# A change to a kernel

A Trainium2 kernel in raw Bass for eight cores. Each change is traced through the code before it is run; then its result is given, and at the end why.

## The inputs

From the reference program:

~~~python
kernel_name = 'mk_adj_resnorm_d2_adj_256_c4acf1'
~~~

The reference program's inputs, by name, type and shape, before any split over the cores:

~~~text
x: float32 [128, 128, 256]
adj: float32 [128, 128, 128]
L0_gnn_w_se: float32 [3, 256]
L0_gnn_b_se: float32 [3]
L0_gnn_conv1_w: float32 [256, 256, 1]
L0_gnn_bn1_g: float32 [256]
L0_gnn_bn1_b: float32 [256]
L0_gnn_bn1_m: float32 [256]
L0_gnn_bn1_v: float32 [256]
L0_gnn_conv2_w: float32 [256, 256, 17]
L0_gnn_bn2_g: float32 [256]
L0_gnn_bn2_b: float32 [256]
L0_gnn_bn2_m: float32 [256]
L0_gnn_bn2_v: float32 [256]
L0_gnn_w_msg: float32 [256, 256]
L0_gnn_b_msg: float32 [256]
L0_gnn_w_ih: float32 [768, 512]
L0_gnn_b_ih: float32 [768]
L0_gnn_w_hh: float32 [768, 256]
L0_gnn_b_hh: float32 [768]
L1_gnn_weight: float32 [256, 256]
L1_gnn_bias: float32 [256]
~~~

## The kernel

This version passes the check below. Parts that the changes do not touch are left out, as marked.

~~~python
from collections import namedtuple
from contextlib import ExitStack
import concourse.bass as bass
from concourse import mybir
F32 = mybir.dt.float32
F32R = mybir.dt.float32r
ALU = mybir.AluOpType
ACT = mybir.ActivationFunctionType
CORES = 8
BATCH = 128
P = 128
KT = 2
D = KT * P
GB = 4
COLS = GB * P
BATCHES = BATCH // CORES
GROUPS = BATCHES // GB
# ... lines 18 to 22 left out
NODE_WINDOWS = P // OUTS
WINDOW = OUTS + TAPS - 1
FREQS = WINDOW // 2
FREQ_ROWS = 2 * FREQS
ROWS = P
WINDOWS = NODE_WINDOWS * FREQ_ROWS // ROWS
# ... lines 29 to 36 left out
Y_BUFFERS = 3
# ... lines 38 to 46 left out
SE_HALF = P // SE_LINES
W_OUT = D + SE_COLS
# ... lines 49 to 52 left out
def rounded_parts(engine, chain, high, low, value):
# ... lines 54 to 56 left out
    engine.tensor_tensor(low, value, high.bitcast(F32), ALU.subtract).then_inc(sem, 1)
# ... lines 58 to 122 left out
def rows_and_taps(nc, ctx, banks, xT, conv1_wT, bn1, identity, row_dft, taps, tap_dft, weights, spectra, w_seT, se_bias, s_nodes):
    lower = Memory(nc, [(Memory.WORK, Memory.HF)])
    upper = Memory(nc, [(Memory.HF, Memory.KEPT)])
    def sb(name, shape, dt=F32, memory=upper):
        return memory("tr_" + name, shape, dt)
# ... lines 128 to 138 left out
    bias = sb("bn1_shift", [P, W_OUT], F32R)
# ... lines 140 to 165 left out
    s_taps = [[sem(f"taps_loaded_{i}_{n}") for n in range(len(OCHUNKS))] for i in range(2)]
# ... lines 167 to 231 left out
    def gpsimd(pool):
# ... lines 233 to 239 left out
        for n, (to, of, other, op) in enumerate(((3, 3, 4, ALU.add), (3, 3, 5, ALU.pow), (0, 0, 3, ALU.mult),
                                                 (2, 2, 0, ALU.mult), (1, 1, 2, ALU.subtract))):
            pool.tensor_tensor(bn[:, to], bn[:, of], bn[:, other], op).then_inc(s_bn, 1)
            pool.wait_ge(s_bn, n + 1)
        def taps_in_low(q):
            for n, part in enumerate(chunks(q)):
                pool.wait_ge(s_ih, chunks_until(q) + n + 1)
                cut = slice(part[0], part[-1] + 1)
                pool.tensor_tensor(taps_low_in[q % 2][:, cut], taps_in[q % 2][:, cut], taps_high_in[:, cut].bitcast(F32),
                                   ALU.subtract).then_inc(s_il, 1)
        for q in range(PAIRS):
            pool.wait_ge(s_xh, q + 1)
            pool.tensor_tensor(xp[q % 2][1][:], x[q % 2][:], xp[q % 2][0][:].bitcast(F32), ALU.subtract).then_inc(s_xl, 1)
# ... lines 253 to 264 left out
        def h_high(q, batches=range(2)):
# ... lines 266 to 291 left out
    def vector(dve):
        def taps_low(of):
            for g in of:
                dve.wait_ge(s_th, g + 1)
                dve.tensor_tensor(weights_of(1, g), transformed(g), weights_of(0, g).bitcast(F32), ALU.subtract).then_inc(s_tl, 1)
# ... lines 297 to 309 left out
        dve.tensor_copy(bias[:, 0:D], b_bank[:, D:2 * D]).then_inc(s_w, 1)
        dve.wait_ge(s_se_in, 32)
        dve.tensor_copy(bias[:, D:W_OUT], se_raw[:]).then_inc(s_w, 1)
        dve.wait_ge(s_w, 5)
        dve.tensor_tensor(bias[32:64, 0:D], b_bank[32:64, D:2 * D], bias[32:64, 0:D].bitcast(F32), ALU.subtract).then_inc(s_w, 1)
        dve.tensor_tensor(bias[32:64, D:W_OUT], se_raw[32:64, :], bias[32:64, D:W_OUT].bitcast(F32), ALU.subtract).then_inc(s_w, 1)
# ... lines 316 to 327 left out
        def taps_in_high(q, n):
            if n < len(chunks(q)):
# ... lines 330 to 333 left out
                cut = slice(part[0], part[-1] + 1)
                dve.tensor_copy(taps_high_in[:, cut], taps_in[q % 2][:, cut]).then_inc(s_ih, 1)
        def h_low(q, batches=range(2)):
            for b in batches:
# ... lines 338 to 340 left out
                dve.scalar_tensor_tensor(hp[q % 2][1][:, b % 2, :], c_banks[b % 3][:, 0:D], 0.0,
                                         hp[q % 2][0][:, b % 2, :].bitcast(F32), ALU.max, ALU.subtract).then_inc(s_hl, 1)
# ... lines 343 to 360 left out
    def tensor(pe):
        def conv1(q, batches=range(2)):
            i = q % 2
            pe.wait_ge(s_xl, q + 1)
            for b in batches:
                wait(pe, s_hl, 2 * q + b - 2)
                to = c_banks[(2 * q + b) % 3][:, 0:W_OUT]
                n = 0
                for l, r in ((0, 0), (0, 1), (1, 0)):
                    for k in range(KT):
                        nc.tensor.matmul(to, xp[i][l][:, k, b * P:(b + 1) * P], w[r][:, k, :], start=n == 0, stop=False)
                        n += 1
                nc.tensor.matmul(to, ones[:], bias[:], start=False, stop=True).then_inc(s_c, 1)
        def taps_of(q, of):
            for g in of:
# ... lines 376 to 381 left out
                for k in range(KT):
                    rows = slice(k * FREQ_ROWS, (k + 1) * FREQ_ROWS)
                    cut = slice(k * P, (k + 1) * P)
                    high, low = taps_high_in[:, at, cut], taps_low_in[q % 2][:, at, cut]
                    terms = [(taps_in[q][:, at, cut], tdft)] if q < WHOLE_PAIRS else [(high, tdft_parts[0]), (high, tdft_parts[1]), (low, tdft_parts[0])]
                    for n, (l, r) in enumerate(terms):
                        mm = nc.tensor.matmul(transformed(g)[:, rows], l, r[:], start=n == 0, stop=n == len(terms) - 1)
                mm.then_inc(s_tm, 1)
        def dft_of(q, halves=range(KT)):
# ... lines 391 to 394 left out
            for k in halves:
                if q >= 1:
                    pe.wait_ge(s_s, KT * (q - 1) + k + 1)
                for b in range(2):
                    for n, (l, r) in enumerate(((0, 0), (0, 1), (1, 0))):
                        mm = nc.tensor.matmul(f_banks[k][:, b * D:(b + 1) * D],
                                              hp[i][l][:, b, k * P:(k + 1) * P], dft[r][:], start=n == 0, stop=n == 2)
                mm.then_inc(s_f, 1)
        pe.wait_ge(s_pool, 3)
        for _ in range(WARM_UP):
# ... lines 405 to 409 left out
        for n in range(2 * KT):
            mm = nc.tensor.matmul(b_bank[:, n * P:(n + 1) * P], all_ones[:], diag[:, n * P:(n + 1) * P], start=True, stop=True)
        mm.then_inc(s_bc, 1)
# ... lines 413 to 416 left out
        for q in range(PAIRS):
# ... lines 418 to 420 left out
            if q == 0:
# ... lines 422 to 424 left out
                continue
# ... lines 426 to 435 left out
def products_and_layers(nc, weights, spectra, ready, work_space, free, xT, adjT, sources, products_f, out):
    with ExitStack() as ctx:
        memory = Memory(nc, free)
        def sb(name, shape, dt=F32):
            return memory("gl_" + name, shape, dt)
# ... lines 441 to 444 left out
        def pair(name, shape):
            return [sb(f"{name}_{part}", shape, F32R) for part in ("high", "low")]
# ... lines 447 to 452 left out
        norm, norm_high, norm_low = (work_space(f"s_norm{part}", [P, BATCHES]) for part in ("", "_high", "_low"))
        w_msg, w_ih, w_hh, w_1, inv, msgp = ([ready[f"{name}_{part}"] for part in ("high", "low")]
# ... lines 455 to 458 left out
        xp = [[ready[f"x{i}_{part}"] for part in ("high", "low")] for i in range(2)]
# ... lines 460 to 462 left out
        eps = sb("eps", [P, GB])
# ... lines 464 to 477 left out
        moments = sb("moments", [P, 3, GB, 2])
        rstd = sb("rstd", [P, 3, GB])
        shift = sb("shift", [P, 2, GB])
        x2 = sb("x2", [P, GB, D])
        x2b = sb("x2b", [P, GB, D])
        up = pair("u", [P, KT, COLS])
        supp = pair("sup", [P, GB, D])
# ... lines 485 to 490 stand in the diff
        rows = rows_and_taps(nc, ctx, ((work[3], gate_banks[1], gate_banks[0]), (work[2], work[4]), (gate_banks[2], work[0], work[1])),
                             *FIRST_STAGE["tensors"], sources["w_se"], sources["bse"], ready["s_nodes"])
        nmp_banks = [(work[3], work[4]), (work[2], gate_banks[1])]
# ... lines 494 to 506 left out
        def z_parts(g, k):
            if (g, k) != (GROUPS - 1, KT - 1):
                return [(slice(0, COLS), bank_z(g, k)[:])]
            half = COLS // 2
            return [(slice(h * half, (h + 1) * half), bank_[:, 0:half]) for h, bank_ in enumerate((gate_banks[2], gate_banks[1]))]
        def adj_parts(g):
            return [p[:] for p in adjp] if g < GROUPS - 1 else [p[:, 0, :] for p in xcp[GROUPS % 2]]
# ... lines 514 to 517 left out
        def last_rows_bank(b):
            return (work[0], work[1], work[2], gate_banks[1])[b][:, 0:D]
        out_banks = (work[0], work[1])
        def y_rows(g, b):
            return y[:, b, :] if g < GROUPS - 1 else last_rows_bank(b)
        def res_of(g):
            return res[:] if g < GROUPS - 1 else r[:].rearrange("p k (h d) -> p (k h) d", d=D)
        def graph_norm(g):
            return 1 if g < GROUPS - 1 else 2
        def result_parts(g):
            return (range(GB),) if g < GROUPS - 1 else (range(GB // 2), range(GB // 2, GB))
# ... lines 529 to 558 left out
        s_yf_first = [[sem(f"first_spectra_loaded_{j}_{v}") for v in range(WINDOWS)] for j in range(2)]
# ... lines 560 to 562 left out
        S = {}
        for name in ("x_high", "x_low", "yf_high", "yf_low", "xc_sum", "xc", "xc_high", "xc_low", "spread", "e", "a",
                     "a_high", "a_low", "adj_high", "adj_low", "msg_sum", "msg_high", "msg_low", "nmp_part", "nmp_sum", "nmp_high",
                     "nmp_low", "r_tanh", "hn_half", "z_tanh", "rn", "n_in", "n_done", "diff", "zdiff", "nx",
                     "u_done", "stats", "moments", "var", "rstd", "x2", "x2b", "u_high", "u_low",
# ... lines 568 to 574 stand in the diff
        pieces = [("w_msg", slice(0, KT)), ("w_hh", slice(0, 1)), ("w_hh", slice(1, 2))]
        pieces += [("w_ih", slice(k, k + 1)) for k in range(2 * KT)]
        pieces += [("w_1", slice(0, KT))]
        turns = {6: (0,), 7: (1, 2), 8: (3,), 9: (4,), 10: (5,), 11: (7,), 12: (6,)}
        s_load = [sem(f"weights_loaded_{j}") for j in range(len(pieces))]
        split_after = {piece: at for at, piece in enumerate(p for f in sorted(turns) for p in turns[f])}
# ... lines 581 to 586 left out
        def split(piece, which):
            name, part = pieces[piece]
            return ready[f"{name}_{which}"][:, part]
# ... lines 590 to 594 left out
        def low_rows(engine, f, done):
            engine.wait_ge(s_hh, f - 1)
            engine.tensor_tensor(hf[f % 2][1], spectra[:, :, 2 * f:2 * f + 2, :], hf[f % 2][0].bitcast(F32), ALU.subtract).then_inc(done, 1)
        def steps(step):
            for g in range(GROUPS + 2):
                step(g, g % 2, g < GROUPS, g + 1 < GROUPS, 0 <= g - 1 < GROUPS, 0 <= g - 2)
        @block.sync
        def _(sp):
# ... lines 603 to 624 left out
            sp.dma_start(ready["inv_raw"][:], sources["inverse"]).then_inc(s_inv_in, 16)
            to = products_f.rearrange("b w f r o -> (b w) f r o")
            for f in range(FREQS):
# ... lines 628 to 635 left out
                sp.dma_start(to[:, f], yf_out[f % Y_BUFFERS][:]).then_inc(stored[f % Y_BUFFERS], 16)
# ... lines 637 to 647 left out
            def step(g, i, now, ahead, behind, last):
# ... lines 649 to 657 left out
                if last:
                    for batches in (range(GB),) if behind else (range(0, 2), range(2, 3)):
                        cut = slice(batches.start, batches.stop)
                        if g - 2 == GROUPS - 1 and batches.start == 0:
                            sp.wait_ge(S["res_beside"], 2)
                        elif g - 2 == GROUPS - 1:
# ... lines 664 to 666 left out
                        sp.dma_start(out[bass.ts(g - 2, GB)][cut].rearrange("b n d -> n b d"), res_of(g - 2)[:, cut]).then_inc(s_out, 16)
            steps(step)
            sp.wait_ge(s_out, 16 * (GROUPS + 2))
        @block.gpsimd
        def _(pool):
            def spread_lines(m):
                half, cut = (m * GB) // SE_HALF, slice((m * GB) % SE_HALF, (m * GB) % SE_HALF + GB)
                pool.wait_ge(s_turned_in, 1)
                wait(pool, S["pe_dist"], m)
                pool.tensor_tensor(spread[:].rearrange("p (b n) -> p b n", b=GB),
                                   turned[:, 2 + half, :].bitcast(F32).unsqueeze(1).broadcast_to([P, GB, P]),
                                   se_mask[:, cut].unsqueeze(2).broadcast_to([P, GB, P]), ALU.mult).then_inc(S["spread"], 1)
            rows.gpsimd(pool)
            for f in range(2, FREQS):
# ... lines 681 to 695 left out
                if f == 7:
                    pool.wait_ge(s_chain, 5)
                    pool.tensor_tensor(bn_raw[:, 1], bn_raw[:, 1], bn_raw[:, 2], ALU.subtract).then_inc(s_chain, 1)
# ... lines 699 to 711 left out
            pool.memset(eps[:], EPS).then_inc(s_init, 1)
# ... lines 713 to 715 left out
            def step(g, i, now, ahead, behind, last):
                def adj_low():
                    pool.wait_ge(S["adj_high"], g)
                    high, low = adj_parts(g - 1)
                    pool.tensor_tensor(low, adj_o[:], high.bitcast(F32), ALU.subtract).then_inc(S["adj_low"], 1)
# ... lines 721 to 725 left out
                def graph_deviations(m):
                    norm = graph_norm(m)
                    pool.wait_ge(S["ymoments"], GB * (m + 1))
                    pool.tensor_tensor(rstd[:, norm, :], moments[:, norm, :, 1], eps[:], ALU.add).then_inc(S["yvar"], 1)
                    pool.wait_ge(S["yvar"], m + 1)
# ... lines 731 to 736 stand in the diff
                    pool.wait_ge(S["var"], g)
                    pool.tensor_tensor(rstd[:, 0, :], rstd[:, 0, :], minus_half[:], ALU.pow).then_inc(S["rstd"], 1)
                if last and now:
                    graph_deviations(g - 2)
# ... lines 741 to 750 left out
        def _(act):
# ... lines 752 to 790 left out
            def conv_high(m):
                for k in range(KT):
                    act.wait_ge(S["xc_sum"], KT * m + k + 1)
                    act.activation(xc[:, k, :], xc[:, k, :], ACT.Relu, bias=bn_raw[:, 1, k:k + 1]).then_inc(S["xc"], 1)
# ... lines 795 to 799 left out
            for f in range(2):
                to, of = first_rows(0, f)
                act.activation(to, of, ACT.Copy).then_inc(s_hh_first, 1)
            for k in range(KT):
                act.wait_ge(rows.s_f, KT * (PAIRS - 1) + k + 1)
                for b in range(2):
                    to, of = last_pair(0, k)
                    act.activation(to[:, b], of[:, b], ACT.Copy).then_inc(s_hh_first, 1)
# ... lines 808 to 811 left out
            for f in range(FREQS):
# ... lines 813 to 816 left out
                parts = slice(1, 2) if f == 0 else slice(0, 2)
                act.activation(b_copy[f % 2][:, parts], b_banks[f % 2][:, parts], ACT.Copy).then_inc(s_b, 1)
# ... lines 819 to 844 left out
            def step(g, i, now, ahead, behind, last):
                def gate_tanh(k):
# ... lines 847 to 849 left out
                    act.activation(r[:, k, :], bank_r(g, k)[:], ACT.Tanh, bias=bg[:, 0, k:k + 1], scale=0.5).then_inc(S["r_tanh"], 1)
                def hidden_half(k):
                    act.wait_ge(S["pe_hn"], KT * g + k + 1)
                    wait(act, S["rn"], KT * g + k)
                    act.activation(hn[:], gate_banks[1 + k][:], ACT.Identity, bias=bg[:, 3, k:k + 1], scale=0.5).then_inc(S["hn_half"], 1)
                def candidate(k):
# ... lines 856 to 858 left out
                    act.activation(n[:, k, :], r[:, k, :], ACT.Tanh, bias=bg[:, 2, k:k + 1]).then_inc(S["n_done"], 1)
                def u_high(m, k, *parts):
                    for part, (cut, _) in enumerate(z_parts(m, k)):
                        if parts and part not in parts:
                            continue
# ... lines 864 to 869 stand in the diff
                    act.activation(adj_parts(g - 1)[0], adj_o[:], ACT.Copy).then_inc(S["adj_high"], 1)
                def last_adj_high():
                    act.wait_ge(s_adjo, 16 * (g + 1))
                    act.wait_ge(S["pe_z"], KT * g)
                    act.activation(adj_parts(g)[0], adj_o[:], ACT.Copy).then_inc(S["adj_high"], 1)
                def z_tanh(k):
                    if k == 0:
                        wait(act, S["zdiff"], KT * g)
# ... lines 878 to 885 stand in the diff
                        act.activation(supp[0][:, b, :], support_of(g - 1, b), ACT.Identity,
                                       scale=rstd[:, 0, b:b + 1]).then_inc(S["sup_high"], 1)
                def last_rows():
                    act.wait_ge(S["shift"], 1)
# ... lines 890 to 906 stand in the diff
                    gate_tanh(0)
                    hidden_half(0)
                if ahead and g >= 1:
                    x_high(g + 1)
                if behind and now:
                    u_high(g - 1, 1)
# ... lines 913 to 921 left out
                if now and not ahead:
                    adj_high()
                    support_high()
# ... lines 925 to 931 left out
                if ahead and g >= 1:
                    exponentials(g + 1)
                if behind and ahead:
                    adj_high()
# ... lines 936 to 946 stand in the diff
                if now:
                    hidden_half(1)
                    if not ahead:
# ... lines 950 to 954 left out
                if now:
                    u_high(g, 0)
# ... lines 957 to 959 left out
        def _(dve):
            def se_lines(turn):
# ... lines 962 to 969 left out
                if turn == 1:
# ... lines 971 to 973 left out
                    dve.tensor_tensor(s_low[:], s_, s_high[:], ALU.subtract).then_inc(s_lines, 1)
                    dve.tensor_tensor(norm[:], s_square[:, :, 0], s_square[:, :, 1], ALU.add).then_inc(s_lines, 1)
                if turn == 2:
                    dve.wait_ge(s_lines, 8)
                    dve.tensor_tensor(norm[:], norm[:], s_square[:, :, 2], ALU.add).then_inc(s_lines, 1)
# ... lines 979 to 982 left out
                if turn == 3:
                    dve.wait_ge(s_lines, 13)
                    dve.tensor_copy(norm_high[:].bitcast(F32R), norm[:]).then_inc(s_lines, 1)
                    dve.wait_ge(s_lines, 14)
                    dve.tensor_tensor(norm_low[:], norm[:], norm_high[:], ALU.subtract).then_inc(s_lines, 1)
# ... lines 988 to 1002 left out
            def messages_low(m):
                for h in range(2):
                    dve.wait_ge(S["msg_high"], KT * m + h + 1)
                    dve.scalar_tensor_tensor(msgp[1][:, h, :], msg_sum[h][:], 0.0, msgp[0][:, h, :].bitcast(F32), ALU.max, ALU.subtract).then_inc(S["msg_low"], 1)
            def adjacency(m):
# ... lines 1008 to 1014 left out
                dve.tensor_tensor(ap[1], a[:], ap[0].bitcast(F32), ALU.subtract).then_inc(S["a_low"], 1)
            def neighbours_low(m):
# ... lines 1017 to 1020 left out
                for k in range(KT):
                    dve.wait_ge(S["nmp_high"], KT * m + k + 1)
                    dve.tensor_tensor(nmpp[m % 2][1][:, k, :], nmp[k][:], nmpp[m % 2][0][:, k, :].bitcast(F32), ALU.subtract).then_inc(S["nmp_low"], 1)
            def x_low(m):
                dve.wait_ge(S["x_high"], m + 1)
                dve.tensor_tensor(xp[m % 2][1][:], x[m % 2][:], xp[m % 2][0][:].bitcast(F32), ALU.subtract).then_inc(S["x_low"], 1)
            def conv_low(m):
                dve.wait_ge(S["xc_high"], m + 1)
                dve.tensor_tensor(xcp[m % 2][1][:], xc[:], xcp[m % 2][0][:].bitcast(F32), ALU.subtract).then_inc(S["xc_low"], 1)
            def spectra_low(m, j):
                dve.wait_ge(S["yf_high"], 2 * (m - 1) + j + 1)
                high, low = yf_parts(m, j)
                dve.tensor_tensor(low, yf[j][:], high.bitcast(F32), ALU.subtract).then_inc(S["yf_low"], 1)
            def first_spectra_low(j):
                high, low = yf_parts(0, j)
                for v in range(WINDOWS):
                    dve.wait_ge(s_yfh_first, WINDOWS * j + v + 1)
                    dve.tensor_tensor(low[:, v::WINDOWS, :], yf[j][:, v::WINDOWS, :], high[:, v::WINDOWS, :].bitcast(F32),
                                      ALU.subtract).then_inc(s_yfl_first, 1)
# ... lines 1040 to 1045 left out
            for f in range(2):
                dve.wait_ge(s_hh_first, f + 1)
                (to, of), (high, _) = first_rows(1, f), first_rows(0, f)
                dve.tensor_tensor(to, of, high.bitcast(F32), ALU.subtract).then_inc(s_hl_first, 1)
            for k in range(KT):
                dve.wait_ge(s_hh_first, 2 + 2 * (k + 1))
                (to, of), (high, _) = last_pair(1, k), last_pair(0, k)
                for b in range(2):
                    dve.tensor_tensor(to[:, b], of[:, b], high[:, b].bitcast(F32), ALU.subtract).then_inc(s_hl_first, 1)
            for f in range(FREQS):
# ... lines 1056 to 1059 left out
                to = yf_out[f % Y_BUFFERS]
                if f == 0:
                    dve.tensor_copy(to[:, 0, :], a_sum[:, 0, :]).then_inc(s_y, 1)
                    dve.tensor_copy(to[:, 1, :], b_sum[:, 1, :]).then_inc(s_y, 1)
                else:
                    dve.tensor_tensor(to[:, 0, :], a_sum[:, 0, :], b_sum[:, 1, :], ALU.subtract).then_inc(s_y, 1)
                    dve.tensor_tensor(to[:, 1, :], a_sum[:, 1, :], b_sum[:, 0, :], ALU.add).then_inc(s_y, 1)
# ... lines 1067 to 1070 left out
                if f == CENTRE_TURN:
                    dve.wait_ge(s_mean, 1)
                    for k in range(KT):
                        dve.tensor_tensor(raw(W_1)[:, k], raw(W_1)[:, k], mean_bank[:, 0:D], ALU.subtract).then_inc(s_centred, 1)
                    dve.wait_ge(s_centred, KT)
                for piece in turns.get(f, ()):
                    dve.wait_ge(s_wh, split_after[piece] + 1)
                    dve.tensor_tensor(split(piece, "low"), raw(piece), split(piece, "high").bitcast(F32), ALU.subtract).then_inc(s_wl, 1)
# ... lines 1079 to 1096 left out
            def step(g, i, now, ahead, behind, last):
                gate_in = (2, 0)
                def reset_and_sum(k):
                    dve.wait_ge(S["r_tanh"], KT * g + k + 1)
                    dve.wait_ge(S["hn_half"], KT * g + k + 1)
                    dve.scalar_tensor_tensor(r[:, k, :], r[:, k, :], 1.0, hn[:], ALU.add, ALU.mult).then_inc(S["rn"], 1)
# ... lines 1103 to 1112 stand in the diff
                    dve.wait_ge(S["n_done"], KT * g + k + 1)
                    if k == 0:
                        wait(dve, S["pe_uT"], g)
                        wait(dve, S["u_low"], KT * g)
                    dve.tensor_tensor(u[:, k, :], x[i][:, k, :], n[:, k, :], ALU.subtract).then_inc(S["diff"], 1)
                    dve.tensor_tensor(n[:, k, :], x[i][:, k, :], n[:, k, :], ALU.add).then_inc(S["nx"], 1)
                    for part, (cut, _) in enumerate(z_parts(g, k)):
                        if part == 1:
                            u_low(g, 0)
# ... lines 1122 to 1124 left out
                        dve.scalar_tensor_tensor(u[:, k, cut], z[:, k, cut], 1.0, u[:, k, cut], ALU.add, ALU.mult).then_inc(S["zdiff"], 1)
                        dve.wait_ge(S["zdiff"], done)
                        dve.wait_ge(S["nx"], KT * g + k + 1)
                        dve.scalar_tensor_tensor(u[:, k, cut], u[:, k, cut], 0.5, n[:, k, cut], ALU.mult, ALU.add).then_inc(S["u_done"], 1)
                def norm_stats(which, source, stats_sem, moments_sem, group, batches=range(GB)):
                    for b in batches:
                        dve.bn_stats(stats[:, which, b, :], source(b)).then_inc(S[stats_sem], 1)
                    dve.wait_ge(S[stats_sem], GB * group + batches.stop)
                    dve.memset(carrier[:], 0.0)
                    for b in batches:
                        dve.bn_aggr(moments[:, which, b, :], stats[:, which, b, :]).then_inc(S[moments_sem], 1)
                def graph_rows(m, h):
                    if m < GROUPS - 1:
# ... lines 1138 to 1142 left out
                def graph_moments(m, batches=range(GB)):
                    if m < GROUPS - 1:
                        dve.wait_ge(S["y"], 2 * m + batches.stop // 2)
                    else:
                        dve.wait_ge(S["pe_rows"], batches.stop)
                    norm_stats(graph_norm(m), lambda b: y_rows(m, b), "ystats", "ymoments", m, batches)
                def results(m):
                    wait(dve, s_out, 16 * m)
                    dve.wait_ge(S["yrstd"], m + 1)
# ... lines 1152 to 1162 stand in the diff
                    dve.scalar_tensor_tensor(shift[:, 1, cut], moments[:, 2, cut, 0], -1.0, rstd[:, 2, cut], ALU.mult, ALU.mult).then_inc(S["yshift"], 1)
                def bias_rows():
                    wait(dve, s_turned, 1)
                    dve.memset(one_rows[:].bitcast(F32), 0.0).then_inc(S["bl_rows"], 1)
                    dve.tensor_copy(bl_rows[:], bl1[:]).then_inc(S["bl_rows"], 1)
                    dve.wait_ge(S["bl_rows"], 2)
                    for row in (0, 32):
                        dve.tensor_scalar(one_rows[row:row + 1, :], ident[row:row + 1, :], 0.0, 1.0, ALU.mult, ALU.add).then_inc(S["bl_rows"], 1)
# ... lines 1171 to 1178 stand in the diff
                if last and now:
                    for h in range(2):
# ... lines 1181 to 1199 stand in the diff
                    reset_and_sum(0)
                if ahead and g >= 1:
                    x_low(g + 1)
                if behind:
                    if now:
                        u_low(g - 1, 1)
                        dve.wait_ge(S["rstd"], g)
                        wait(dve, S["x2b"], GB * (g - 1))
                        for b in range(GB):
# ... lines 1209 to 1223 stand in the diff
                    spectra_low(g + 1, 0)
                    message_sums(g + 1)
                    messages_low(g + 1)
                if last and now:
# ... lines 1228 to 1231 left out
                if behind and now:
                    support_low()
                if now and not ahead:
                    for h in range(2):
                        graph_rows(g - 1, h)
                    graph_moments(g - 1)
# ... lines 1238 to 1244 left out
                if now:
                    if g < GROUPS - 1:
                        u_low(g, 0)
# ... lines 1248 to 1252 left out
        def _(pe):
            def products(out_, pairs, first=True, last=True):
                calls = [c for l, r_ in pairs for c in ((l[0], r_[0]), (l[0], r_[1]), (l[1], r_[0]))]
                for j, (l, r_) in enumerate(calls):
                    mm = nc.tensor.matmul(out_, l, r_, start=first and j == 0, stop=last and j == len(calls) - 1)
                return mm
# ... lines 1259 to 1268 left out
            def multiply(f):
# ... lines 1270 to 1274 left out
                for r_, bank_ in ((0, a_banks[f % 2]), (1, b_banks[f % 2])):
                    parts = slice(r_, r_ + 1) if f == 0 else slice(0, 2)
                    j = 0
                    for l, m in ((0, 0), (0, 1), (1, 0)):
# ... lines 1279 to 1284 left out
                        for k in range(KT):
                            cut = slice(k * FREQ_ROWS + 2 * f + parts.start, k * FREQ_ROWS + 2 * f + parts.stop)
                            mm = nc.tensor.matmul(bank_[:, parts], hf[f % 2][l][:, k, r_, :], weights[m][:, cut, 0:D], start=j == 0, stop=j == 5)
                            j += 1
                mm.then_inc(s_mm, 1)
            def turn_lines():
                pe.wait_ge(s_lines, 20)
                for part, lines in enumerate((left, right)):
                    for half in range(2):
                        mm = nc.tensor.transpose(work[2][:, bass.ts(2 * part + half, P)],
                                                 lines[:, bass.ts(half, SE_HALF), :].rearrange("p b r -> p (b r)"), ident[:])
                mm.then_inc(s_turned, 1)
            def message(m):
                pe.wait_ge(S["x_low"], m + 1)
                for b in range(GB):
                    if m >= 2 and b % 2 == 0:
                        pe.wait_ge(S["x2"], GB * (m - 2) + b + 2)
                    to = msg_banks(m)[b // 2][:, (b % 2) * D:(b % 2 + 1) * D]
                    mm = products(to, [([p[:, k, b * P:(b + 1) * P] for p in xp[m % 2]], [p[:, k, :] for p in w_msg]) for k in range(KT)])
                mm.then_inc(S["pe_msg"], 1)
# ... lines 1305 to 1308 left out
            def transform_back(m, j):
                parts = [p.rearrange("r (b w) o -> r w b o", w=WINDOWS) for p in yf_parts(m, j)]
                if m > 0:
                    pe.wait_ge(S["yf_low"], 2 * (m - 1) + j + 1)
                for v in range(WINDOWS):
                    if m == 0:
                        pe.wait_ge(s_yfl_first, WINDOWS * j + v + 1)
                    mm = products(conv_banks(m)[j][:].rearrange("p (b o) -> p b o", b=2), [([p[:, v, :] for p in inv], [p[:, v] for p in parts])],
                                  first=v == 0, last=v == WINDOWS - 1)
                mm.then_inc(S["pe_yf"], 1)
            def turn_conv(m):
                pe.wait_ge(S["conv_nodes"], 2 * (m + 1))
                for k in range(KT):
                    for b in range(GB):
                        at = (b % 2) * D + k * P
                        mm = nc.tensor.transpose(conv_banks(m)[k][:, b * P:(b + 1) * P], xc[:, b // 2, at:at + P], ident[:])
                mm.then_inc(S["pe_convT"], 1)
            def neighbour_sums(m):
                pe.wait_ge(S["a_low"], m + 1)
                pe.wait_ge(S["msg_low"], KT * (m + 1))
                for k in range(KT):
                    for b in range(GB):
                        cols = slice(b * P, (b + 1) * P)
                        d0 = (b % 2) * D + k * P
                        to = nmp_banks[k][b // 2][:, (b % 2) * D:(b % 2 + 1) * D]
                        high, low = [p[:, b // 2, d0:d0 + P] for p in msgp]
                        nc.tensor.matmul(to.rearrange("p (s n) -> p s n", s=2), high, a_parts[:, :, cols], start=True, stop=False)
                        mm = nc.tensor.matmul(to[:, 0:P], low, ap[0][:, cols], start=False, stop=True)
                    mm.then_inc(S["pe_nmp"], 1)
            rows.tensor(pe)
            for f in range(FREQS):
                multiply(f)
                if f == MEAN_TURN:
                    pe.wait_ge(s_load[W_1], 16)
                    pe.wait_ge(s_mean_matrix, 1)
                    for k in range(KT):
                        mm = nc.tensor.matmul(mean_bank[:, 0:D], ready["mean_matrix"][:], raw(W_1)[:, k], start=k == 0, stop=k == KT - 1)
                    mm.then_inc(s_mean, 1)
# ... lines 1347 to 1377 left out
            def step(g, i, now, ahead, behind, last):
# ... lines 1379 to 1407 left out
                def gate_z(k):
# ... lines 1409 to 1414 left out
                    for cut, sums in z_parts(g, k):
                        cut_terms = [(w, [p[:, cut] for p in r_]) for w, r_ in terms + conv_terms(i, KT + k)]
# ... lines 1417 to 1420 left out
                def graph_sums(m):
                    pe.wait_ge(S["adj_low"], m + 1)
                    if last and now:
                        pe.wait_ge(S["xc_sum"], KT * min(g + 1, GROUPS))
                    for b in range(GB):
                        if b % 2 == 0:
                            pe.wait_ge(S["sup_low"], GB * m + b + 2)
                        cols = slice(b * P, (b + 1) * P)
                        mm = products(out_banks[b // 2][:, (b % 2) * D:(b % 2 + 1) * D],
                                      [([p[:, cols] for p in adj_parts(m)], [p[:, b, :] for p in supp])])
                        if b % 2:
                            mm.then_inc(S["pe_out"], 1)
                def supports():
                    pe.wait_ge(S["u_low"], KT * g)
                    for b in range(GB):
                        mm = products(support_of(g - 1, b),
                                      [([p[:, k, b * P:(b + 1) * P] for p in up], [p[:, k, :] for p in w_1]) for k in range(KT)])
                    mm.then_inc(S["pe_sup"], 1)
                def last_rows():
                    halves = result_parts(g - 1)
                    def turn(k, part):
                        pe.wait_ge(S["u_done"], KT * (g - 1) + k + 1 + k * part)
                        for b in halves[part]:
                            mm = turn_rows(k, b)
                        return mm
                    def support(b, k, parts):
                        for l, w in parts:
                            mm = nc.tensor.matmul(support_of(g - 1, b), up[l][:, k, b * P:(b + 1) * P], w_1[w][:, k, :],
                                                  start=(l, w, k, b % 2) == (0, 0, 0, 0), stop=(l, k, b % 2) == (1, KT - 1, 1))
                        return mm
# ... lines 1451 to 1456 left out
                    pe.wait_ge(S["sup_low"], GB * (g - 1))
                    pe.wait_ge(S["u_high"], KT * (g - 1) + 1)
                    for b in range(GB):
                        support(b, 0, ((0, 0), (0, 1)))
                    turn(1, 1).then_inc(S["pe_uT"], 1)
# ... lines 1462 to 1482 stand in the diff
                                        first=False, last=False)
# ... lines 1484 to 1497 stand in the diff
                        residual(b).then_inc(S["pe_rows"], 1)
                if behind and not now:
                    last_rows()
# ... lines 1501 to 1508 left out
                if behind and now:
# ... lines 1510 to 1514 left out
                    for b in range(GB):
                        for k in range(KT):
                            mm = turn_rows(k, b)
                    mm.then_inc(S["pe_uT"], 1)
# ... lines 1519 to 1547 left out
                if ahead:
                    turn_conv(g + 1)
                    if behind:
                        pe.wait_ge(S["sup_low"], GB * g)
# ... lines 1552 to 1555 left out
def _fourier_constants():
# ... lines 1557 to 1559 left out
        both = np.stack([np.cos(angle), sign * np.sin(angle)], axis=2)
# ... lines 1561 to 1572 left out
    inverse = np.zeros((WINDOWS, NODE_WINDOWS // WINDOWS, FREQ_ROWS, P))
    for w in range(NODE_WINDOWS):
        v, part = divmod(w, NODE_WINDOWS // WINDOWS)
        inverse[v, part, :, w * OUTS:(w + 1) * OUTS] = waves(np.arange(OUTS), -1).T * weight[:, None] / WINDOW
    return {"tap_dft": tap_dft.reshape(P, -1).astype(np.float32),
            "row_dft": row_dft.reshape(P, -1).astype(np.float32),
            "inverse_dft": inverse.reshape(WINDOWS, ROWS, P).transpose(1, 0, 2).astype(np.float32)}
def _layouts(inputs):
# ... lines 1581 to 1599 left out
    split = {
        "xT": x.reshape(CORES * GROUPS, GB, P, KT, P).transpose(0, 3, 4, 1, 2).reshape(CORES, GROUPS, KT, P, COLS),
        "adjT": adj.reshape(CORES * GROUPS, GB, P, P).transpose(0, 3, 1, 2).reshape(CORES, GROUPS, P, COLS),
# ... lines 1603 to 1621 left out
def kernel(**inputs):
# ... lines 1623 to 1632 left out
    products_f = nc.dram_tensor("products_f", (BATCHES, NODE_WINDOWS, FREQS, 2, D), F32, kind="Internal").ap()
# ... lines 1634 to 1637 left out
    sources = {"w_msg": t["w_msgT"], "w_se": t["w_seT"], "w_hh": t["w_hhT"], "w_ih": t["w_ihT"], "w_1": t["w_l1"],
               "ident": t["identity"], "bse": t["se_bias"], "bmsg": t["msg_bias"], "bl1": t["l1_bias"],
               "bg_raw": t["gate_bias"], "bn2": t["bn2"], "inverse": t["inverse_dft"]}
# ... lines 1641 to 1645 left out
~~~

## The check

Each version is built for the chip and then run in the instruction-level simulator with its race detector on. The run must end, and the outputs must be finite and agree with the reference within bounds. A version can fail by a data race, a semaphore race, a deadlock, NaN or inf, wrong values, a read of memory that it has not written, or a refusal by the build. The simulator fills memory that was never written with NaN and refuses most reads of bytes that still belong to an earlier tile.

## Change 1, to the kernel above

~~~diff
--- before.py
+++ after.py
@@ -485,6 +485,7 @@
         y = sb("y", [P, GB, D])
         res = sb("res", [P, GB, D])
         one_rows = sb("one_rows", [P, P], F32R)
+        unread = sb("unread", [P, 1])
         bl_rows = sb("bl_rows", [P, D], F32R)
         gate_banks = [bank(f"gate_{i}") for i in range(3)]
         work = [bank(f"work_{i}") for i in range(5)]
@@ -568,7 +569,7 @@
                      "sup_high", "sup_low", "shift", "y", "ystats", "ymoments", "yvar", "yrstd", "res",
                      "pe_msg", "pe_dist", "pe_nmp", "pe_r", "pe_hn", "pe_in", "pe_z",
                      "pe_yf", "conv_nodes", "pe_convT", "pe_uT", "pe_sup", "pe_out", "bl_rows", "x2_beside", "pe_rows",
-                     "yshift", "res_beside"):
+                     "yshift", "res_beside", "u_low_beside"):
             S[name] = sem("q_" + name)
         s_out = sem("out_stored")
         block = ctx.enter_context(nc.Block())
@@ -731,6 +732,9 @@
                     pool.tensor_tensor(rstd[:, norm, :], rstd[:, norm, :], minus_half[:], ALU.pow).then_inc(S["yrstd"], 1)
                 if behind and not now:
                     adj_low()
+                    for part, (cut, _) in enumerate(z_parts(g - 1, 1)):
+                        pool.wait_ge(S["u_high"], KT * g + part)
+                        pool.tensor_tensor(up[1][:, 1, cut], u[:, 1, cut], up[0][:, 1, cut].bitcast(F32), ALU.subtract).then_inc(S["u_low_beside"], 1)
                 if behind and now:
                     pool.wait_ge(S["moments"], GB * g)
                     pool.tensor_tensor(rstd[:, 0, :], moments[:, 0, :, 1], eps[:], ALU.add).then_inc(S["var"], 1)
@@ -864,6 +868,8 @@
                         act.wait_ge(S["u_done"], KT * m + k + 1 + part)
                         wait(act, S["pe_sup"], m)
                         act.activation(up[0][:, k, cut], u[:, k, cut], ACT.Copy).then_inc(S["u_high"], 1)
+                        if (m, k, part) == (GROUPS - 1, KT - 1, 0):
+                            act.activation(unread[:], eps[:, 0:1], ACT.Sqrt)
                 def adj_high():
                     act.wait_ge(s_adjo, 16 * g)
                     wait(act, S["pe_out"], 2 * (g - 1))
@@ -878,8 +884,8 @@
                     for part, (cut, sums) in enumerate(z_parts(g, k)):
                         act.wait_ge(S["pe_z"], KT * g + k + 1 + part)
                         act.activation(z[:, k, cut], sums, ACT.Tanh, bias=bg[:, 1, k:k + 1], scale=0.5).then_inc(S["z_tanh"], 1)
-                def support_high():
-                    for b in range(GB):
+                def support_high(batches=range(GB)):
+                    for b in batches:
                         if b % 2 == 0:
                             act.wait_ge(S["pe_sup"], g + (0 if now else b // 2))
                             act.wait_ge(S["rstd"], g + (0 if now else b // 2))
@@ -890,17 +896,20 @@
                     for b in range(2):
                         act.activation(x2[:, b, :], row_banks(now)[0][:, b * D:(b + 1) * D], ACT.Identity,
                                        bias=shift[:, 0, b:b + 1], scale=rstd[:, 0, b:b + 1]).then_inc(S["x2"], 1)
-                def deviations(norm, from_, to):
-                    for part, batches in enumerate(result_parts(GROUPS - 1)):
-                        cut = slice(batches.start, batches.stop)
-                        act.wait_ge(S[from_], GB * (GROUPS - 1) + batches.stop)
-                        act.activation(rstd[:, norm, cut], moments[:, norm, cut, 1], ACT.Sqrt, bias=eps[:, 0:1]).then_inc(S[to], 1)
+                def deviations(norm, from_, to, batches):
+                    cut = slice(batches.start, batches.stop)
+                    act.wait_ge(S[from_], GB * (GROUPS - 1) + batches.stop)
+                    act.activation(rstd[:, norm, cut], moments[:, norm, cut, 1], ACT.Sqrt, bias=eps[:, 0:1]).then_inc(S[to], 1)
+                def last_result(b):
+                    act.wait_ge(S["yshift"], b // 2 + 1)
+                    act.activation(res_of(GROUPS - 1)[:, b, :], last_rows_bank(b), ACT.Identity,
+                                   bias=shift[:, 1, b:b + 1], scale=rstd[:, 2, b:b + 1]).then_inc(S["res_beside"], 1)
                 def last_results():
-                    for part, batches in enumerate((range(0, 2), range(3, 4))):
-                        act.wait_ge(S["yshift"], part + 1)
-                        for b in batches:
-                            act.activation(res_of(GROUPS - 1)[:, b, :], last_rows_bank(b), ACT.Identity,
-                                           bias=shift[:, 1, b:b + 1], scale=rstd[:, 2, b:b + 1]).then_inc(S["res_beside"], 1)
+                    deviations(2, "ymoments", "yvar", range(0, 2))
+                    last_result(0)
+                    deviations(2, "ymoments", "yvar", range(2, GB))
+                    last_result(1)
+                    last_result(3)
                     act.wait_ge(S["res_beside"], 3)
                     act.dma_start(out[BATCHES - 1], res_of(GROUPS - 1)[:, GB - 1]).then_inc(s_out, 16)
                 if now:
@@ -936,11 +945,12 @@
                     support_high()
                 if behind and not now:
                     u_high(g - 1, 1)
-                    deviations(0, "moments", "var")
-                    support_high()
+                    for batches in result_parts(g - 1):
+                        deviations(0, "moments", "var", batches)
+                    support_high(range(0, 2))
                     last_rows()
+                    support_high(range(2, GB))
                 if last and not behind:
-                    deviations(2, "ymoments", "yvar")
                     last_results()
                 if ahead:
                     conv_nodes(g + 1, 1)
@@ -1103,10 +1113,8 @@
                     dve.wait_ge(S["rn"], KT * g + k + 1)
                     dve.wait_ge(S["pe_in"], KT * g + k + 1)
                     dve.tensor_tensor(r[:, k, :], gate_banks[gate_in[k]][:], r[:, k, :], ALU.add).then_inc(S["n_in"], 1)
-                def u_low(m, k, *parts):
+                def u_low(m, k):
                     for part, (cut, _) in enumerate(z_parts(m, k)):
-                        if parts and part not in parts:
-                            continue
                         dve.wait_ge(S["u_high"], KT * m + k + 1 + part)
                         dve.tensor_tensor(up[1][:, k, cut], u[:, k, cut], up[0][:, k, cut].bitcast(F32), ALU.subtract).then_inc(S["u_low"], 1)
                 def blend(k):
@@ -1152,11 +1160,11 @@
                     for b in range(GB):
                         dve.tensor_scalar(res[:, b, :], y[:, b, :], moments[:, 1, b, 0:1], rstd[:, 1, b:b + 1],
                                           ALU.subtract, ALU.mult).then_inc(S["res"], 1)
-                def inverses(norm, from_, to):
-                    for part, batches in enumerate(result_parts(GROUPS - 1)):
-                        cut = slice(batches.start, batches.stop)
-                        dve.wait_ge(S[from_], GROUPS + part)
-                        dve.reciprocal(rstd[:, norm, cut], rstd[:, norm, cut]).then_inc(S[to], 1)
+                def inverse(norm, from_, to, part):
+                    batches = result_parts(GROUPS - 1)[part]
+                    cut = slice(batches.start, batches.stop)
+                    dve.wait_ge(S[from_], GROUPS + part)
+                    dve.reciprocal(rstd[:, norm, cut], rstd[:, norm, cut]).then_inc(S[to], 1)
                 def last_shift(part, batches):
                     cut = slice(batches.start, batches.stop)
                     dve.wait_ge(S["yrstd"], GROUPS + part)
@@ -1171,8 +1179,7 @@
                     dve.tensor_tensor(bl_rows[32:64, :], bl1[32:64, :], bl_rows[32:64, :].bitcast(F32), ALU.subtract).then_inc(S["bl_rows"], 1)
                 def support_low(batches=range(GB)):
                     for b in batches:
-                        if b % 2 == 0:
-                            dve.wait_ge(S["sup_high"], GB * (g - 1) + b + 2)
+                        dve.wait_ge(S["sup_high"], GB * (g - 1) + b + 1)
                         dve.scalar_tensor_tensor(supp[1][:, b, :], support_of(g - 1, b),
                                                  rstd[:, 0, b:b + 1], supp[0][:, b, :].bitcast(F32),
                                                  ALU.mult, ALU.subtract).then_inc(S["sup_low"], 1)
@@ -1181,19 +1188,19 @@
                         graph_rows(g - 2, h)
                     graph_moments(g - 2)
                 if last and not behind:
-                    for batches in result_parts(g - 2):
-                        graph_moments(g - 2, batches)
-                    inverses(2, "yvar", "yrstd")
-                    for part, batches in enumerate(result_parts(g - 2)):
-                        last_shift(part, batches)
+                    graph_moments(g - 2, range(0, 2))
+                    graph_moments(g - 2, range(2, 3))
+                    inverse(2, "yvar", "yrstd", 0)
+                    last_shift(0, range(0, 2))
+                    graph_moments(g - 2, range(3, GB))
+                    inverse(2, "yvar", "yrstd", 1)
+                    last_shift(1, range(2, GB))
                     dve.tensor_scalar(res_of(g - 2)[:, 2, :], last_rows_bank(2), moments[:, 2, 2, 0:1], rstd[:, 2, 2:3],
                                       ALU.subtract, ALU.mult).then_inc(S["res"], 1)
                 if behind:
                     for part, batches in enumerate(result_parts(g - 1)):
                         dve.wait_ge(S["pe_uT"], g + part)
                         norm_stats(0, lambda b: row_banks(now)[b // 2][:, (b % 2) * D:(b % 2 + 1) * D], "stats", "moments", g - 1, batches)
-                        if not now:
-                            u_low(g - 1, 1, part)
                 if g == 0:
                     bias_rows()
                 if now:
@@ -1209,15 +1216,18 @@
                             dve.tensor_scalar(x2[:, b, :], row_banks(now)[b // 2][:, (b % 2) * D:(b % 2 + 1) * D],
                                               moments[:, 0, b, 0:1], rstd[:, 0, b:b + 1], ALU.subtract, ALU.mult).then_inc(S["x2"], 1)
                     else:
-                        inverses(0, "var", "rstd")
+                        for part in range(2):
+                            inverse(0, "var", "rstd", part)
                         dve.wait_ge(S["rstd"], g)
                         dve.scalar_tensor_tensor(shift[:, 0, 0:2], moments[:, 0, 0:2, 0], -1.0, rstd[:, 0, 0:2], ALU.mult, ALU.mult).then_inc(S["shift"], 1)
-                        support_low(range(0, 2))
-                        dve.wait_ge(S["rstd"], g + 1)
-                        support_low(range(2, GB))
-                        for b in range(2, GB):
+                        def rows_beside(b):
                             dve.tensor_scalar(x2[:, b, :], row_banks(now)[1][:, (b - 2) * D:(b - 1) * D], moments[:, 0, b, 0:1],
                                               rstd[:, 0, b:b + 1], ALU.subtract, ALU.mult).then_inc(S["x2_beside"], 1)
+                        dve.wait_ge(S["rstd"], g + 1)
+                        rows_beside(2)
+                        support_low(range(0, 2))
+                        rows_beside(3)
+                        support_low(range(2, GB))
                 if now:
                     blend(0)
                 if ahead and g >= 1:
@@ -1462,21 +1472,21 @@
                     pe.wait_ge(S["u_low"], KT * (g - 1) + 1)
                     for b in range(GB):
                         support(b, 0, ((1, 0),))
+                    for part, batches in enumerate(halves):
+                        pe.wait_ge(S["u_high"], KT * g + part)
+                        for b in batches:
+                            support(b, KT - 1, ((0, 0), (0, 1)))
+                    for part, batches in enumerate(halves):
+                        pe.wait_ge(S["u_low_beside"], part + 1)
+                        for b in batches:
+                            mm = support(b, KT - 1, ((1, 0),))
+                        mm.then_inc(S["pe_sup"], 1)
                     pe.wait_ge(S["bl_rows"], 5)
                     pe.wait_ge(S["y"], 2 * (g - 1))
                     pe.wait_ge(S["e"], g)
                     pe.wait_ge(S["z_tanh"], KT * g + 1)
                     for b in range(GB):
                         nc.tensor.matmul(last_rows_bank(b), one_rows[:], bl_rows[:], start=True, stop=False)
-                    for part, batches in enumerate(halves):
-                        pe.wait_ge(S["u_high"], KT * g + part)
-                        for b in batches:
-                            support(b, KT - 1, ((0, 0), (0, 1)))
-                    for part, batches in enumerate(halves):
-                        pe.wait_ge(S["u_low"], KT * g + part)
-                        for b in batches:
-                            mm = support(b, KT - 1, ((1, 0),))
-                        mm.then_inc(S["pe_sup"], 1)
                 def last_graph():
                     def neighbours(b):
                         return products(last_rows_bank(b), [([p[:, b * P:(b + 1) * P] for p in adj_parts(g - 2)], [p[:, b, :] for p in supp])],
@@ -1484,14 +1494,14 @@
                     def residual(b):
                         return nc.tensor.matmul(last_rows_bank(b), ident[:], x2[:, b, :], start=False, stop=True)
                     pe.wait_ge(S["adj_low"], g - 1)
-                    pe.wait_ge(S["sup_low"], GB * (g - 2) + 2)
                     for b in range(0, 2):
+                        pe.wait_ge(S["sup_low"], GB * (g - 2) + b + 1)
                         neighbours(b)
                     for b in range(0, 2):
                         pe.wait_ge(S["x2"], GB * (g - 2) + b + 1)
                         residual(b).then_inc(S["pe_rows"], 1)
-                    pe.wait_ge(S["sup_low"], GB * (g - 1))
                     for b in range(2, GB):
+                        pe.wait_ge(S["sup_low"], GB * (g - 2) + b + 1)
                         neighbours(b)
                     for b in range(2, GB):
                         pe.wait_ge(S["x2_beside"], b - 1)
~~~

### Trace

1. The diff in order.
 - `unread` [P,1] is added before `bl_rows`.
 - Semaphore `u_low_beside` is added.
 - Pool at g=4 now writes `up[1][:, 1, cut]`.
 - ACT runs an extra Sqrt from `eps` into `unread` inside `u_high`.
 - `support_high` takes `batches`. `deviations` handles one part per call. `last_result(b)` is split out and `last_results` is interleaved.
 - ACT at g=4 runs supports 0-1, then `last_rows`, then supports 2-3.
 - DVE: `u_low` loses its parts. `inverse` handles one part per call. `support_low` waits per batch with `b + 1`. The g=5 order is interleaved, the g=4 `u_low` is gone, and `rows_beside` is interleaved.
 - PE: the last supports move ahead of the bias matmuls, and `last_graph` waits per batch.

2. Constants: GROUPS=4, GB=4, KT=2, and g runs 0..5. At g=4, `behind` and `last` hold without `now`. At g=5 only `last` holds.

3. The allocator body is left out, so no total can be formed. It is written once in the printed calls, at (3,1,0), and nothing reads it. Is `eps` ordered before it? ACT has already waited on `S["rstd"]` up to 3. Pool produces that after its `var` add, which reads `eps`, and that add follows the memset on Pool. Pool's own wait on `s_init` is in left-out lines.

4. Pool's new subtract. `u_high` counts 2 per group for m=0..2 (6), then 7 for (3,0) and 8, 9 for the two halves of (3,1). Pool waits `KT * g + part` = 8, 9, which fits. `u` was finished before ACT read it (`u_done`), so that ordering is inherited. Could PE still be reading the old `up[1][:, 1]` of group 2? ACT's `wait(act, S["pe_sup"], m)` with m=3 precedes `u_high`, so those reads are over. All operands are in SBUF, so Pool may touch them. The `adj_low()` in front of it waits `adj_high` 4, which comes from ACT's `last_adj_high` (its call is in left-out lines). `u_high` needs nothing later from Pool.

5. Removed `u_low` increments. `u_low` ends at 7: six from groups 0..2 and one from (3,0). PE's printed wait in `last_rows` is `KT * (g - 1) + 1` = 7. The old waits for 8 and 9 became `u_low_beside` 1 and 2, which Pool supplies. No printed wait asks for more than 7.

6. PE order at g=4. Partial sums for k=0 already sit in the support banks before this block, so continuing with k=1 before the `z_tanh` wait opens no new bank. `start` is true only at (0,0,0,b even), so the odd batch overwrites clear bits and later terms add. The bias matmuls into `last_rows_bank` still follow `y` 6, `e` 4 and `z_tanh` 9. `pe_sup` reaches 4 and 5.

7. g=4 for a cycle. ACT: `u_high`; `deviations` wait `moments` 14 and 16, giving `var` 4 and 5; supports 0-1 wait `pe_sup` 4 and `rstd` 4; `last_rows` waits `shift` 1; supports 2-3 wait 5 and 5. DVE: stats; inverses wait `var` 4 and 5; shift; `rows_beside(2)`; `support_low` 0-1 waits `sup_high` 13 and 14; `rows_beside(3)`; then 15 and 16. Each wait is fed by something already issued, so there is no cycle.

8. g=5. DVE moments 0-1 bring `ymoments` to 14 and moment 2 to 15. ACT's first deviation gives `yvar` 4, DVE then gives `yrstd` 4 and `yshift` 1, and ACT does result 0. DVE moment 3 gives 16, ACT gives `yvar` 5, DVE gives `yshift` 2, and ACT does results 1 and 3. `res_beside` 2 still means batches 0 and 1. The four rows lie in four different banks (`work[0]`, `work[1]`, `work[2]`, `gate_banks[1]`), so ACT's results 0, 1 and 3 and DVE's result 2 never share one here.

9. PE `last_graph`: `sup_low` 13..16, `x2` 13 and 14, `x2_beside` 1 and 2. All are reached, and in batch order.

10. `support_low` runs at g=1..3 and at g=4. The old code was `if b % 2 == 0: dve.wait_ge(S["sup_high"], GB * (g - 1) + b + 2)`. For b=0 at g=1 it waited for 2, so ACT had finished both batches of the pair. The new wait is `GB * (g - 1) + b + 1`, which is 1 at b=0. After ACT's first increment, DVE reads `support_of(0, 0)` while ACT goes straight on to `support_of(0, 1)`. ACT has no wait at odd b.

11. Do batches 0 and 1 share a bank? The definition of `support_of` is left out. The printed `start=(l, w, k, b % 2) == (0, 0, 0, 0)` and `stop=(l, k, b % 2) == (1, KT - 1, 1)` open and close one group per pair. That is right only if both batches lie in one bank: an odd batch in its own bank would never be given a `start`. So batches 0-1 share one bank and 2-3 another, 256 fp32 each.

12. What orders the DVE read of batch 0 against the ACT read of batch 1? DVE waits only for increment 1. ACT waits for nothing from DVE. Both cover 128 partitions of one bank, so all four quadrants. The Trainium skill's PSUM page says two different engines on one bank and quadrant collide, ScalarE read with VectorE read included, even at disjoint columns. Each read covers 256 columns and takes hundreds of nanoseconds, so the overlap is nearly certain. It repeats for batches 2 and 3 and in every group.

13. Is the old wait's form telling? Elsewhere the printed code keeps readers apart by bank. In the first stage DVE waits `2 + 2 * (k + 1)`, both batches, before `last_pair(1, k)`. ACT takes `row_banks(now)[0]` while DVE takes `[1]`. The per-batch wait breaks that separation. As plain bytes both accesses are reads and the values would be right, so the outcome depends on the check counting read against read in a bank.

14. Weighing. Counts, cycles and buffer reuse close. The one fault is the unordered ACT and DVE reads of one support bank, first met at g=1 and present on every schedule. The forecast is a PSUM bank conflict reported as a data race. The main doubt is whether two reads are enough for the detector.

Verdict before the run: it fails with a data race (chance of passing: 42 in 100).

### Result

The version failed with a data race.

~~~text
PsumBankConflict: PSUM bank conflict (core 0): DVE READ(gl_work_3) and the earlier Activation READ(gl_work_3) both use PSUM bank 6, partitions 0-31, and nothing orders them: the earlier instruction is Activation instruction #183 and engine DVE is only synchronized with Activation instructions through #182.
Prior Instruction I-924 : ACT Activation out=[dt.float32r@gl_sup_high_136_set+256:[[1024, 128], [1, 256]]] in=[dt.float32@gl_work_3_set+256:[[512, 128], [1, 256]], 0, dt.float32@gl_rstd_130_set+1:[[12, 128], [1, 1]], 0] func=ActivationFunctionType.Identity  update:S[gl_q_sup_high]++1
Current Instruction I-1603 : DVE TensorScalarPtr wait:S[gl_q_sup_high]>=1 out=[dt.float32r@gl_sup_low_137_set:[[1024, 128], [1, 256]]] in=[dt.float32@gl_work_3_set:[[512, 128], [1, 256]], dt.float32@gl_rstd_130_set:[[12, 128], [1, 1]], dt.float32@gl_sup_high_136_set:[[1024, 128], [1, 256]]] op0=AluOpType.mult reverse0=False op1=AluOpType.subtract reverse1=False apply_transpose=False is_tensor_scalar_addr=False is_scalar_tensor_tensor=True is_tensor_tensor_scan=False negate_second_output=False  update:S[gl_q_sup_low]++1
~~~

## Trying a fix

Steps 10 to 12 found it: the DVE instruction reads `gl_work_3` from offset 0 (batch 0) after `sup_high` 1, while Activation #183 reads from 256 (batch 1), both in bank 6. The changed wait in `support_low` must cover the pair again.

~~~diff
--- before.py
+++ after.py
@@ -1180,5 +1180,6 @@
                 def support_low(batches=range(GB)):
                     for b in batches:
-                        dve.wait_ge(S["sup_high"], GB * (g - 1) + b + 1)
+                        if b % 2 == 0:
+                            dve.wait_ge(S["sup_high"], GB * (g - 1) + b + 2)
                         dve.scalar_tensor_tensor(supp[1][:, b, :], support_of(g - 1, b),
                                                  rstd[:, 0, b:b + 1], supp[0][:, b, :].bitcast(F32),
~~~

At even `b` DVE now waits until ACT has read both batches of the bank; odd `b` inherits that. At g=4 the waits are 14 and 16, and ACT reaches both from `rstd` and `shift`, which DVE issues earlier, so no cycle arises. Supports 2-3 lie in the other bank. The new order, the Pool subtract and the per-batch PE waits stay. What remains is a second fault in the g=4 or g=5 order that the early stop hid. Chance of passing: 85 in 100.

The patched version passed the check.

The run confirms that the pair wait in `support_low` orders the reads; the patched version was not run on a chip. It cures the fault and gives up the change's per-batch wait there, so DVE's read of an even batch can no longer overlap ACT's read of the odd one. That "Supports 2-3 lie in the other bank" stays an inference, since `support_of` is left out. The second fault that the forecast feared did not show.

## Why change 1 failed

The deciding rule, in the message and on the Trainium skill's PSUM page, is that two engines must be kept apart by bank and quadrant, read against read included. Before the change the pair wait at even `b` did this: ACT had left the bank. A chip could be harmed when the reads overlap: the page records `PSUM_COLLISION`, status 1004 and mostly wrong data for colliding readers. This kernel on a chip: not run.

The trace in hindsight. The forecast was right, by the real cause; steps 10 to 12 decided it and hold, apart from one remark about timing. Step 12's "the overlap is nearly certain" is a guess: only the missing order is fixed, and DVE may arrive late. Step 11 inferred the shared bank from the `start` and `stop` flags because `support_of` is left out; the message confirms it for batches 0 and 1, while batches 2 and 3 stay inferred. Step 14's doubt, whether two reads are enough for the detector, is settled: they are. The patched version passed with the reordered g=4 and g=5 code in place, which agrees with steps 7 to 9. Steps 3 and 4 rested partly on left-out lines.

To carry over. When a semaphore wait is narrowed from a pair of tiles to one, check whether any later instruction of the producer that nothing orders against the consumer on the other engine touches the same PSUM bank and 32-partition quadrant, even if both only read disjoint columns.
